# A change to a kernel

A Trainium2 kernel in raw Bass. Each change is traced through the code before it is run; then its result is given, and at the end why.

## The inputs

The reference program's inputs, by name, type and shape:

~~~text
x: float32 [8, 64, 512]
ctx_1024: float32 [8, 1601, 512]
L0_xattn_Wq: float32 [512, 512]
L0_xattn_bq: float32 [512]
L0_xattn_Wk: float32 [512, 512]
L0_xattn_bk: float32 [512]
L0_xattn_Wv: float32 [512, 512]
L0_xattn_bv: float32 [512]
L0_attn_Wq: float32 [512, 512]
L0_attn_Wk: float32 [512, 512]
L0_attn_Wv: float32 [512, 512]
L0_attn_gq: float32 [32]
L0_attn_gk: float32 [32]
L0_attn_Wo: float32 [512, 512]
L0_attn_bo: float32 [512]
L0_attn_ln_w: float32 [512]
L0_attn_ln_b: float32 [512]
L0_ffn_gate_w: float32 [8, 512]
L0_ffn_w_gate: float32 [8, 256, 512]
L0_ffn_w_up: float32 [8, 256, 512]
L0_ffn_w_down: float32 [8, 512, 256]
~~~

## The kernel

This version passes the check below. Parts that the changes do not touch are left out, as marked.

~~~python
from contextlib import ExitStack
import concourse.bass as bass
from concourse import mybir
B, S, D = 8, 64, 512
KEYS = 1601
P = 128
DC = D // P
PAIRS = B // 2
FULL = KEYS // P
TAIL = KEYS - FULL * P
KT = FULL + 1
GT = 2
GROUPS = -(-KT // GT)
CHUNKS = [(0, 4), (4, 8), (8, FULL), (FULL, KT)]
NCH = len(CHUNKS)
HEADS, HD = 16, 32
HPC = P // HD
THRESH, SHARP = 0.29514, 15.0
EPS = 1e-5
NORM_EPS = 1e-12
E, I = 8, 256
IC = I // P
SLOTS = P
EROWS = 512
MAXR = -(-EROWS // SLOTS)
OWN = 2
NVEC = 4
ROWV = 2 * D + 2 * HD
STEPS = ("sum", "on", "y", "norm", "a2", "v", "q", "graw", "k", "kT", "turn", "align0", "align1", "gT", "col", "o", "hnorm", "h", "route", "rank")
BY_SCORES = {0: ("sum",), 1: ("on",), 2: ("y",), 3: ("norm",), 4: ("a2",), 5: ("v",), 6: ("q", "graw", "k"), 7: ("kT",), 8: ("turn",),
             10: ("align0", "align1"), 12: ("gT",), 13: ("col",)}
BY_MAX = ("o",)
BY_SUMS = {1: ("hnorm", "h"), 2: ("route",), 3: ("rank",)}
LAST_SCORES = {0: ("sum",), 1: ("on",), 2: ("y",), 3: ("norm",), 5: ("a2",), 6: ("v",), 8: ("q", "graw")}
LAST_MAX = ("k",)
LAST_SUMS = {0: ("kT",), 2: ("turn",)}
_B, _L = PAIRS - 2, PAIRS - 1
ENDING = ((_L, "sum"), (_B, "align0"), (_B, "align1"), (_L, "on"), (_B, "gT"), (_B, "col"), (_L, "y"), (_L, "norm"), (_B, "o"),
# ... lines 39 to 41 left out
MAX_AT = {5: 0, 9: 1, 13: 2}
MOVES = KT + NCH // 2
AFTER = dict(zip(STEPS, STEPS[1:] + ("end",)))
LINKS = {"sum": 1, "y": 2, "q": 1, "k": 1, "o": 2, "route": 5, "rank": 2}
LINK_AT = {}
ATT_LINKS = 0
# ... lines 48 to 50 left out
LINK_AT["end"] = ATT_LINKS
SOFT_LINKS = NCH + 2
COUNT_LINKS = 3
ROUND_LINKS = 3 + E
def program(nc, A):
    f32, f16, i32 = mybir.dt.float32, mybir.dt.float16, mybir.dt.int32
    ALU, ACT, AX = mybir.AluOpType, mybir.ActivationFunctionType, mybir.AxisListType
    scale = float(D) ** -0.5
    ctx = ExitStack()
    with ctx:
        def sb(name, shape, dt=f32):
            return ctx.enter_context(nc.sbuf_tensor(name + "_sb", shape, dt))
        def sem(name):
            return ctx.enter_context(nc.semaphore(name))
        CTX = sb("CTX", [P, 2 * KT * D])
        ctxb = CTX[:, :].rearrange("p (k t d) -> p k t d", k=2, t=KT)
        CT = sb("CT", [P, 2 * 2 * DC * GT * P])
        ctxT = CT[:, :].rearrange("p (a k c n) -> p a k c n", a=2, k=2, c=DC)
        iotaS = CT[:, 0:E * SLOTS]
        PR = sb("PR", [P, KEYS + KT * P])
        prow = PR[:, 0:KEYS]
        probs = PR[:, KEYS:KEYS + KT * P].rearrange("p (t q) -> p t q", t=KT)
        pick = PR[:, 0:PAIRS * E * SLOTS // 2].bitcast(f16).rearrange("p (a n) -> p a n", a=PAIRS)
        QK = sb("QK", [P, DC * B * S])
        qk = QK[:, :].rearrange("p (c n) -> p c n", c=DC)
# ... lines 76 to 78 left out
        WV = sb("WV", [P, DC * D])
        wv = WV[:, :].rearrange("p (c n) -> p c n", c=DC)
        AW = sb("AW", [P, 3 * DC * D])
        awq, awk, awv = (AW[:, i * DC * D:(i + 1) * DC * D].rearrange("p (c n) -> p c n", c=DC) for i in range(3))
        AO = sb("AO", [P, DC * D])
        awo = AO[:, :].rearrange("p (c n) -> p c n", c=DC)
        WQK = sb("WQK", [P, 2 * DC * D])
        wq = WQK[:, 0:DC * D].rearrange("p (c n) -> p c n", c=DC)
# ... lines 87 to 89 left out
        XW = DC * 2 * I + IC * D
        FF = sb("FF", [P, OWN * XW])
        xall = AW[:, 0:PAIRS * D].rearrange("p (a d) -> p a d", a=PAIRS)
        xn = AW[:, PAIRS * D:2 * PAIRS * D].rearrange("p (a d) -> p a d", a=PAIRS)
        xnT = AW[:, 2 * PAIRS * D:3 * PAIRS * D].rearrange("p (c n) -> p c n", c=DC)
        qpT = AO[:, :].rearrange("p (c n) -> p c n", c=DC)
# ... lines 96 to 102 left out
        def tile(name):
            return sb(name, [P, D])
        qcur = sb("qcur", [P, DC, P])
# ... lines 106 to 117 left out
        vec = sb("vec", [P, NVEC, DC])
# ... lines 119 to 121 left out
        before = sb("before", [P, P], f16)
        ones16 = sb("ones16", [P, P], f16)
        token = sb("token", [P, PAIRS], f16)
# ... lines 125 to 130 left out
        call = sb("call", [P, PAIRS])
        ccur = sb("ccur", [P, 1])
# ... lines 133 to 142 left out
        onehot = sb("onehot", [P, E], f16)
        onesum = sb("onesum", [P, E], f16)
        slot = sb("slot", [P, PAIRS])
        cnt = sb("cnt", [P, 16])
# ... lines 147 to 149 left out
        tok = sb("tok", [SLOTS, 3, E])
        idxg = sb("idxg", [SLOTS, E], i32)
        idxs = sb("idxs", [SLOTS, E], i32)
        def bank(name, n=1):
            return ctx.enter_context(nc.psum_tensor(name, [P, n * 512], f32))
        TR = [bank("TR0"), bank("TR1")]
        SC = bank("SC", 3)
        ST = bank("ST")
        AB = [bank("A0"), bank("A1")]
        def is_last(p):
            return isinstance(p, int) and p == PAIRS - 1
        def places_of(p):
            if is_last(p):
                return x1_l, vs_l, rawT_l, normT_l, XR_l, TR[0], TR[1]
            return x1_own, vs_own, rawT_own, normT_own, XR_own, AB[0], AB[1]
        def gate_up(e):
            return AB[e % 2][:, 0:2 * IC * SLOTS].rearrange("p (m n) -> p m n", m=2 * IC)
        chunk_scores = [SC[:, lo * P:hi * P] for lo, hi in CHUNKS[:-1]] + [ST[:, 0:TAIL]]
        down_bank = [SC[:, 0:D], SC[:, D:2 * D]]
        scratch = nc.dram_tensor("rows", (B * S, 2 * D), f32, kind="Internal").ap()
        names = """passed x_in0 x_in1 wq_in wkT_in vec_in rowv_in wv_in aq_in ak_in av_in awo_in gwT_in
            half_made part_made const_made bias_made ln0_eps ln0_pow xn_made xnT_turned xnT_act xnT_dve
            qp_made qp_moved qk_made qk_moved c_made c_moved gmul gred masks_zeroed
            qcur_made turned0 turned1 moved0 moved1 scored shift_made exp_made pv_chunk rsum_made on_made on_turned pvt_made
            x_loaded xbv_made y_made x1_made x1b_made var1 pow1
            a2_made ratio_made a2_turned rawT_made normT_made v_made v_moved q_made q_sq ssq powq qh_made
            k_made k_sq ssk powk k_moved graw_made graw_moved gates_made vp_made q_turned qmask_act qmask_dve
            k_turned kT_made al_made scaled_made res_made resbd_made col_made gq_made gq_turned gqT_made cgT_made
            o_made x2_made var3 pow3 h_made h_turned hT_made lg_made top_made en_made hot_made
            xr_made xr_free rank_made sum_hot slot_made iota_made count_made rounds_made
            pick_made tok_made idx_made x_turned xT_moved gu_made gate_made act_made y2_made yout_made
            pro_chain soft_chain att_chain round_chain""".split()
        s = {n: sem(n) for n in names}
        s_ctx = [[sem(f"ctx_in{k}{c}") for c in range(NCH)] for k in range(2)]
# ... lines 184 to 187 left out
        def earlier(eng, name, n):
            if not isinstance(n, int) or n > 0:
                eng.wait_ge(s[name], n)
        def earlier_last(eng, name, n):
            if isinstance(n, int) and n > 0:
                eng.wait_ge(s[name], n)
        def settle(eng):
            eng.sem_inc(s["passed"], 1)
        def turned_bank(bank):
            return bank[:, :].rearrange("p (c n) -> p c n", c=DC)
        def move_keys(eng, copy, p, k, t):
            if t >= KT:
                return
            grp, w = t // GT, P if t < FULL else TAIL
            eng.wait_ge(s[f"turned{k}"], MOVES * p + t + 1)
            earlier(eng, "scored", GROUPS * p + (grp - 1 if grp else 0))
            copy(ctxT[:, grp % 2, k, :, (t % GT) * P:(t % GT) * P + w], turned_bank(TR[k])[:, :, 0:w]).then_inc(s[f"moved{k}"], 1)
        def move_numerators(eng, copy, p, c):
            lo, hi = CHUNKS[c]
            w = P if c < NCH - 1 else TAIL
            eng.wait_ge(s[f"turned{c % 2}"], MOVES * p + KT + c // 2 + 1)
            copy(probs[0:w, lo:hi, :], TR[c % 2][0:w, 0:(hi - lo) * P].rearrange("p (t q) -> p t q", q=P)).then_inc(s[f"moved{c % 2}"], 1)
        @block.sync
        def _(sp):
            def load_ctx(b, k, c):
                lo, hi = CHUNKS[c]
                if c < NCH - 1:
                    src = A["ctx"][bass.ds(b, 1), 0:FULL * P, :].rearrange("a (p t) d -> p (a t) d", t=FULL)[:, lo:hi, :]
                    sp.dma_start(ctxb[:, k, lo:hi, :], src).then_inc(s_ctx[k][c], 16)
                else:
                    src = A["ctx"][bass.ds(b, 1), FULL * P:KEYS, :].rearrange("a p d -> p (a d)")
                    sp.dma_start(ctxb[0:TAIL, k, FULL, :], src).then_inc(s_ctx[k][c], 16)
            def load_pair(p):
                for c in range(NCH):
                    earlier(sp, "pv_chunk", NCH * (p - 1) + c + 1)
                    for k in range(2):
                        load_ctx(2 * p + k, k, c)
            def load_weight(dst, name, signal):
                sp.dma_start(dst, A[name].rearrange("(c p) n -> p c n", p=P)).then_inc(s[signal], 16)
            def load_expert(e):
                sp.dma_start(wgu[e], A["wgu"][e]).then_inc(s_w[e], 16)
                sp.dma_start(wdn[e], A["wdn"][e]).then_inc(s_w[e], 16)
            def load_x(p):
                earlier(sp, "x1_made", p)
                sp.dma_start(xrow[:, :], A["x"][bass.ds(p * P, P), :]).then_inc(s["x_loaded"], 16)
            def store_rows(p):
                sp.wait_ge(s["xr_made"], p + 1)
                sp.dma_start(scratch[bass.ds(p * P, P), :], places_of(p)[4][:, :]).then_inc(s["xr_free"], 16)
            sp.sem_inc(s["xr_free"], 16)
            for i in range(2):
                sp.dma_start(xall[:, 2 * i:2 * i + 2, :], A["x"][2 * i * P:(2 * i + 2) * P, :].rearrange("(a p) d -> p a d", p=P)).then_inc(s[f"x_in{i}"], 16)
            load_weight(wq, "wq", "wq_in")
            load_weight(wkT, "wkT", "wkT_in")
            load_x(0)
            load_pair(0)
            load_weight(wv, "wv", "wv_in")
            sp.wait_ge(s["qk_made"], DC)
            sp.wait_ge(s["c_made"], 1)
            load_weight(awq, "awq", "aq_in")
            load_weight(awk, "awk", "ak_in")
            load_weight(awv, "awv", "av_in")
            load_weight(awo, "awo", "awo_in")
            load_pair(1)
            for e in range(OWN):
                load_expert(e)
            with sp.Fori(1, PAIRS - 1) as p:
                load_x(p)
                load_pair(p + 1)
                store_rows(p - 1)
            load_x(PAIRS - 1)
            sp.wait_ge(s["pv_chunk"], NCH * PAIRS)
            for e in range(OWN, OWN + 4):
                load_expert(e)
            sp.wait_ge(s["y_made"], PAIRS)
            load_expert(OWN + 4)
            sp.wait_ge(s["col_made"], PAIRS)
            load_expert(E - 1)
            store_rows(PAIRS - 2)
            store_rows(PAIRS - 1)
            sp.wait_ge(s["xr_free"], 16 * PAIRS + 16)
        @block.gpsimd
        def _(pool):
# ... lines 270 to 286 left out
            g.iota(token[:], pattern=[[P, PAIRS]], base=1, channel_multiplier=1,
                   allow_small_or_imprecise_dtypes=True).then_inc(s["const_made"], 1)
            pool.dma_start(vec[:], A["vec"]).then_inc(s["vec_in"], 16)
            pool.dma_start(rowv[:], A["rowv"].partition_broadcast(P)).then_inc(s["rowv_in"], 16)
            pool.dma_start(gwT[:], A["gwT"]).then_inc(s["gwT_in"], 16)
            for i in range(2):
                pool.wait_ge(s["ln0_eps"], i + 1)
                g.tensor_tensor(rstd[:, 2 * i:2 * i + 2], rstd[:, 2 * i:2 * i + 2], nhalf[:, 0:2], ALU.pow).then_inc(s["ln0_pow"], 1)
            def pair_inputs(p):
                pool.wait_ge(s["qk_moved"], DC)
                pool.wait_ge(s["c_moved"], 1)
                earlier(pool, "scored", GROUPS * p)
                earlier(pool, "shift_made", p)
                g.tensor_copy(qcur[:], qk[:, :, bass.ds(p * P, P)]).then_inc(s["qcur_made"], 1)
                g.tensor_copy(ccur[:], call[:, bass.ds(p, 1)]).then_inc(s["qcur_made"], 1)
            def add_bv(p):
                pool.wait_ge(s["x_loaded"], 16 * p + 16)
                g.tensor_tensor(xrow[:], xrow[:], bv, ALU.add).then_inc(s["xbv_made"], 1)
            def attention(p, step):
                x1, vs, rawT, normT, XR, A0, A1 = places_of(p)
                if step == "norm":
                    pool.wait_ge(s["half_made"], 3)
                    pool.wait_ge(s["var1"], 3 * p + 3)
                    g.tensor_tensor(rstd[:, 0:3], rstd[:, 0:3], halves[:], ALU.pow).then_inc(s["pow1"], 1)
                elif step == "a2":
                    pool.wait_ge(s["a2_made"], p + 1)
                    g.tensor_tensor(x1[:, :], x1[:, :], bo, ALU.add).then_inc(s["x1b_made"], 1)
                elif step == "q":
                    pool.wait_ge(s["ssq"], p + 1)
                    g.tensor_tensor(rn[:, 0:HEADS], ss[:, 0:HEADS], nhalf[:, 0:HEADS], ALU.pow).then_inc(s["powq"], 1)
                elif step == "k":
                    pool.wait_ge(s["ssk"], p + 1)
                    g.tensor_tensor(rn[:, HEADS:], ss[:, HEADS:], nhalf[:, HEADS:], ALU.pow).then_inc(s["powk"], 1)
                elif step == "turn":
                    pool.wait_ge(s["gates_made"], p + 1)
                    pool.wait_ge(s["v_moved"], p + 1)
                    v3 = vs[:, :].rearrange("p (h d) -> p h d", h=HEADS)
                    g.tensor_tensor(v3, v3, gates[:, HEADS:].unsqueeze(2).to_broadcast([P, HEADS, HD]), ALU.mult).then_inc(s["vp_made"], 1)
                elif step == "hnorm":
                    pool.wait_ge(s["var3"], p + 1)
                    g.tensor_tensor(rstd[:, 3:4], rstd[:, 3:4], nhalf[:, 0:1], ALU.pow).then_inc(s["pow3"], 1)
                elif step == "rank":
                    pool.wait_ge(s["rank_made"], p + 1)
                    g.tensor_tensor(onesum[:], onesum[:], onehot[:], ALU.add).then_inc(s["sum_hot"], 1)
            pair_inputs(0)
            pool.wait_ge(s["rowv_in"], 16)
            pool.wait_ge(s["aq_in"], 16)
            pool.wait_ge(s["ak_in"], 16)
            for n in range(2 * DC):
# ... lines 336 to 338 left out
                if n >= 2:
                    pool.wait_ge(s["gred"], n - 1)
                g.tensor_tensor((sq, kh)[n % 2][:, :].rearrange("p (h d) -> p h d", h=HEADS), w, gv, ALU.mult).then_inc(s["gmul"], 1)
            pool.wait_ge(s["qk_made"], DC)
            g.memset(WQK[:], 0.0).then_inc(s["masks_zeroed"], 1)
            with pool.Fori(1, PAIRS - 1) as p:
                pair_inputs(p)
                add_bv(p - 1)
                for step in STEPS:
                    attention(p - 1, step)
            pair_inputs(PAIRS - 1)
            add_bv(PAIRS - 2)
            for step in STEPS[:STEPS.index("turn") + 1]:
                attention(PAIRS - 2, step)
            add_bv(PAIRS - 1)
            pool.wait_ge(s["scored"], GROUPS * PAIRS)
            g.iota(iotaS.rearrange("p (e i) -> p e i", e=E), pattern=[[EROWS, E], [1, SLOTS]], base=0, **loose).then_inc(s["iota_made"], 1)
            for p, step in ENDING:
                attention(p, step)
            pool.wait_ge(s["rounds_made"], 1)
            nr = pool.value_load(rounds[0:1, 0:1], min_val=1, max_val=MAXR)
            pool.wait_ge(s["xr_free"], 16 * PAIRS + 16)
            with pool.Fori(0, nr) as r:
                pool.wait_ge(s["idx_made"], 2 * r + 2)
                settle(pool)
                for e in range(E):
                    g.indirect_dma_start(out=got[e], out_offset=None, in_=scratch[:, :],
                                         in_offset=bass.IndirectOffsetOnAxis(ap=idxg[:, e:e + 1], axis=0)).then_inc(s_got[e], 16)
                for e in range(E):
                    pool.wait_ge(s["yout_made"], E * r + e + 1)
                    settle(pool)
                    g.indirect_dma_start(out=A["out"][:, :], out_offset=bass.IndirectOffsetOnAxis(ap=idxs[:, e:e + 1], axis=0),
                                         in_=yout[e % 2][0:SLOTS, :], in_offset=None,
                                         bounds_check=B * S - 1, oob_is_err=False).then_inc(s_stored[e % 2], 16)
                for i in range(2):
                    pool.wait_ge(s_stored[i], 16 * (E // 2) * (r + 1))
                settle(pool)
        @block.scalar
        def _(act):
            a = nc.scalar
            for t in range(0, PAIRS, 2):
                act.wait_ge(s["xnT_turned"], t + 1)
                a.copy(xnT[:, :, t * P:(t + 1) * P], turned_bank(TR[0])).then_inc(s["xnT_act"], 1)
            act.wait_ge(s["vec_in"], 16)
            for m in range(DC):
                act.wait_ge(s["qp_made"], m + 1)
                a.activation(qpT[:, m, :], AB[m % 2][:, :], ACT.Identity, bias=vec[:, 0, m:m + 1]).then_inc(s["qp_moved"], 1)
            for m in range(DC):
                act.wait_ge(s["qk_made"], m + 1)
                a.copy(qk[:, m, :], AB[m % 2][:, :]).then_inc(s["qk_moved"], 1)
            act.wait_ge(s["c_made"], 1)
            a.copy(call[:], ST[:, 0:PAIRS]).then_inc(s["c_moved"], 1)
            def exponentials(p):
                act.wait_ge(s["shift_made"], p + 1)
                earlier(act, "pv_chunk", NCH * p)
                for c, (lo, hi) in enumerate(CHUNKS):
                    keys = slice(lo * P, min(hi * P, KEYS))
                    a.activation(prow[:, keys], chunk_scores[c], ACT.Exp, bias=mx[:, NCH + 2:NCH + 3], scale=scale,
                                 accum_out=esum[:, c:c + 1]).then_inc(s["exp_made"], 1)
            def attention(p, step):
                x1, vs, rawT, normT, XR, A0, A1 = places_of(p)
                if step == "sum":
                    act.wait_ge(s["rsum_made"], p + 1)
                    act.wait_ge(s["pv_chunk"], NCH * (p + 1))
                    a.activation(on[:], ST[:, :], ACT.Identity, scale=esum[:, NCH + 1:NCH + 2]).then_inc(s["on_made"], 1)
                elif step == "on":
                    act.wait_ge(s["on_turned"], p + 1)
                    a.copy(rawT[:, :, :], turned_bank(A1)).then_inc(s["pvt_made"], 1)
                elif step == "a2":
                    act.wait_ge(s["a2_turned"], p + 1)
                    a.copy(rawT[:, :, :], turned_bank(A1)).then_inc(s["rawT_made"], 1)
                elif step == "v":
                    act.wait_ge(s["v_made"], p + 1)
                    act.wait_ge(s["ratio_made"], p + 1)
                    a.activation(vs[:, :], A0[:, :], ACT.Identity, scale=ratio[:, 0:1]).then_inc(s["v_moved"], 1)
                elif step == "q":
                    act.wait_ge(s["q_made"], p + 1)
                    a.activation(sq[:], A1[:, :], ACT.Square).then_inc(s["q_sq"], 1)
                elif step == "k":
                    act.wait_ge(s["k_made"], p + 1)
                    a.copy(kh[:], A0[:, :]).then_inc(s["k_moved"], 1)
                    act.wait_ge(s["ssq"], p + 1)
                    a.activation(sq[:], A0[:, :], ACT.Square).then_inc(s["k_sq"], 1)
                elif step == "graw":
                    act.wait_ge(s["graw_made"], p + 1)
                    a.copy(graw[:], ST[:, 0:2 * HEADS]).then_inc(s["graw_moved"], 1)
                elif step == "kT":
                    act.wait_ge(s["k_turned"], p + 1)
                    a.copy(rawT[:, :, :], turned_bank(A0)).then_inc(s["kT_made"], 1)
                elif step == "turn":
                    act.wait_ge(s["q_turned"], p + 1)
                    for j in range(2):
                        q = slice(HD * j, HD * (j + 1))
                        a.copy(qmask[q, :, j, :], turned_bank(A1)[q, :, :]).then_inc(s["qmask_act"], 1)
                    act.wait_ge(s["gates_made"], p + 1)
                    a.copy(gq[:, :].rearrange("p (h d) -> p h d", h=HEADS),
                           gates[:, 0:HEADS].unsqueeze(2).to_broadcast([P, HEADS, HD])).then_inc(s["gq_made"], 1)
                elif step in ("align0", "align1"):
                    half = int(step[-1])
                    act.wait_ge(s["scaled_made"], 2 * p + half + 1)
                    a.activation(res[:, 2 * half:2 * half + 2, :], res[:, 2 * half:2 * half + 2, :], ACT.Tanh,
                                 scale=SHARP / 2, bias=tbias[:, 0:1]).then_inc(s["res_made"], 1)
                elif step == "gT":
                    act.wait_ge(s["gq_turned"], p + 1)
                    a.copy(gqT, turned_bank(A1)).then_inc(s["gqT_made"], 1)
                elif step == "h":
                    act.wait_ge(s["h_turned"], p + 1)
                    a.copy(normT[:, :, :], turned_bank(A1)).then_inc(s["hT_made"], 1)
                elif step == "route":
                    act.wait_ge(s["top_made"], p + 1)
                    a.activation(sm[:, 2:3], sm[:, 0:1], ACT.Exp, scale=-1.0).then_inc(s["en_made"], 1)
            act.wait_ge(s["bias_made"], 1)
            for t in range(KT):
                move_keys(act, a.copy, 0, 0, t)
            exponentials(0)
            for c in range(0, NCH, 2):
                move_numerators(act, a.copy, 0, c)
            def pair(p, by_scores, by_max, by_sums):
# ... lines 457 to 485 left out
        def _(dve):
            v = nc.vector
            def linker(name, base):
                n = [0]
                def step(ins, settled=False):
                    n[0] += 1
                    ins.then_inc(s[name], 1)
                    dve.wait_ge(s[name], base + n[0])
                    if settled:
                        settle(dve)
                return step, n
# ... lines 497 to 510 left out
                v.tensor_copy(xnT[:, :, t * P:(t + 1) * P], turned_bank(TR[1])).then_inc(s["xnT_dve"], 1)
            def maximum(p, c):
                link, _ = linker("soft_chain", SOFT_LINKS * p + c)
                dve.wait_ge(s["scored"], GROUPS * p + min(CHUNKS[c][1] // GT, GROUPS - 1) + (c == NCH - 1))
                link(v.tensor_reduce(mx[:, c:c + 1], chunk_scores[c], AX.X, ALU.max))
            def shift(p):
                maximum(p, NCH - 1)
                link, n = linker("soft_chain", SOFT_LINKS * p + NCH)
                link(v.tensor_reduce(mx[:, NCH:NCH + 1], mx[:, 0:NCH], AX.X, ALU.max))
                dve.wait_ge(s["qcur_made"], 2 * p + 2)
                link(v.tensor_tensor(mx[:, NCH + 1:NCH + 2], mx[:, NCH:NCH + 1], ccur[:], ALU.add))
                v.tensor_scalar(mx[:, NCH + 2:NCH + 3], mx[:, NCH + 1:NCH + 2], ccur[:, 0:1], -scale, ALU.subtract, ALU.mult).then_inc(s["shift_made"], 1)
                assert n[0] + NCH == SOFT_LINKS
            def heads(x):
                return x[:, :].rearrange("p (h d) -> p h d", h=HEADS)
            links_made = [ATT_LINKS * (PAIRS - 2)]
            def attention(p, step):
                x1, vs, rawT, normT, XR, A0, A1 = places_of(p)
                def start(k):
                    return linker("att_chain", links_made[0] if isinstance(p, int) else ATT_LINKS * p + LINK_AT[k])
                def statistics(link, x, i):
                    link(v.bn_stats(st[:, i, :], x), settled=True)
                    link(v.bn_aggr(mv[:, i, :], st[:, i, :]))
# ... lines 534 to 620 left out
                elif step == "rank":
                    dve.wait_ge(s["rank_made"], p + 1)
                    link(v.tensor_tensor(rt[:, 1, :], A1[:, 0:E], ebase[:], ALU.add))
                    link(v.tensor_tensor(rt[:, 1, :], rt[:, 1, :], onehot[:], ALU.mult))
                    v.tensor_reduce(slot[:, bass.ds(p, 1)], rt[:, 1, :], AX.X, ALU.add).then_inc(s["slot_made"], 1)
                    dve.wait_ge(s["sum_hot"], p + 1)
                assert LINK_AT[step] + n[0] == LINK_AT[AFTER[step]]
                if isinstance(p, int):
                    links_made[0] += n[0]
            def choose(i):
                v.tensor_scalar(pick[:, i, :], iotaS, slot[:, i:i + 1], None, ALU.is_equal).then_inc(s["pick_made"], 1)
            dve.wait_ge(s["const_made"], 8)
            dve.wait_ge(s["vec_in"], 16)
# ... lines 634 to 668 left out
            for p, step in ENDING:
# ... lines 670 to 676 left out
                elif (p, step) == (PAIRS - 1, "hnorm"):
                    dve.wait_ge(s["slot_made"], PAIRS - 1)
                    choose(PAIRS - 2)
            dve.wait_ge(s["slot_made"], PAIRS)
            choose(PAIRS - 1)
            link, n = linker("round_chain", 0)
            dve.wait_ge(s["count_made"], 1)
            link(v.tensor_reduce(cnt[:, 0:1], AB[0][:, 0:E], AX.X, ALU.max))
            link(v.tensor_scalar(cnt[:, 2:2 + MAXR - 1], limits[:], cnt[:, 0:1], None, ALU.is_lt))
            link(v.tensor_reduce(cnt[:, 1:2], cnt[:, 2:2 + MAXR - 1], AX.X, ALU.add))
            v.tensor_scalar(rounds[0:1, 0:1], cnt[0:1, 1:2], 1.0, None, ALU.add).then_inc(s["rounds_made"], 1)
            assert n[0] == COUNT_LINKS
            dve.wait_ge(s["rounds_made"], 1)
            nr = dve.value_load(rounds[0:1, 0:1], min_val=1, max_val=MAXR)
            with dve.Fori(0, nr) as r:
                link, n = linker("round_chain", COUNT_LINKS + ROUND_LINKS * r)
                dve.wait_ge(s["tok_made"], r + 1)
                link(v.tensor_scalar(tok[:, 0, :], ST[0:SLOTS, 0:E], 0.0, 2.0 * B * S, ALU.is_equal, ALU.mult))
                v.tensor_scalar(idxg[:], ST[0:SLOTS, 0:E], -1.0, 0.0, ALU.add, ALU.max).then_inc(s["idx_made"], 1)
                link(v.tensor_scalar(tok[:, 1, :], ST[0:SLOTS, 0:E], -1.0, None, ALU.add))
                v.tensor_tensor(idxs[:], tok[:, 0, :], tok[:, 1, :], ALU.add).then_inc(s["idx_made"], 1)
                dve.wait_ge(s["pick_made"], PAIRS * r + PAIRS)
                link(v.tensor_scalar(slot[:], slot[:], float(-SLOTS), None, ALU.add))
                def move_x(e):
                    dve.wait_ge(s["x_turned"], E * r + e + 1)
                    if e >= 2:
                        dve.wait_ge(s["gu_made"], E * r + e - 1)
                    v.tensor_copy(xsT[:, e % 2, :, :], TR[e % 2][:, 0:DC * SLOTS].rearrange("p (c n) -> p c n", c=DC)).then_inc(s["xT_moved"], 1)
                def finish(e):
                    dve.wait_ge(s["y2_made"], E * r + e + 1)
                    if e >= 2:
                        dve.wait_ge(s_stored[e % 2], 16 * ((E // 2) * r + e // 2))
                    v.tensor_tensor(yout[e % 2][0:SLOTS, :], down_bank[e % 2][0:SLOTS, :], got[e][:, D:], ALU.add).then_inc(s["yout_made"], 1)
# ... lines 710 to 726 left out
        def _(pe):
            t_ = nc.tensor
            pe.wait_ge(s["const_made"], 8)
            def turn_rows(bank, rows, n, w=P):
                for c in range(DC):
                    last = t_.transpose(bank[:, c * w:c * w + n], rows[:, c * P:(c + 1) * P], ident[0:n, 0:n])
                return last
            def project(bank, left, right):
                for c in range(DC):
                    last = t_.matmul(bank[:, :], left[:, c, :], right[:, c, :], start=(c == 0), stop=(c == DC - 1))
                return last
            for t in range(PAIRS):
                pe.wait_ge(s["xn_made"], t + 1)
                earlier(pe, ("xnT_act", "xnT_dve")[t % 2], t // 2)
                turn_rows(TR[t % 2], xn[:, t, :], P).then_inc(s["xnT_turned"], 1)
            pe.wait_ge(s["wq_in"], 16)
            pe.wait_ge(s["xnT_act"], PAIRS // 2)
            pe.wait_ge(s["xnT_dve"], PAIRS // 2)
            for m in range(DC):
                earlier(pe, "qp_moved", m - 1)
                for c in range(DC):
                    last = t_.matmul(AB[m % 2][:, :], wq[:, c, m * P:(m + 1) * P], xnT[:, c, :], start=(c == 0), stop=(c == DC - 1))
                last.then_inc(s["qp_made"], 1)
            pe.wait_ge(s["wkT_in"], 16)
            pe.wait_ge(s["qp_moved"], DC)
            for m in range(DC):
                earlier(pe, "qk_moved", m - 1)
                for c in range(DC):
                    last = t_.matmul(AB[m % 2][:, :], wkT[:, c, m * P:(m + 1) * P], qpT[:, c, :], start=(c == 0), stop=(c == DC - 1))
                last.then_inc(s["qk_made"], 1)
            pe.wait_ge(s["vec_in"], 16)
            for p in range(PAIRS):
                for c in range(DC):
                    last = t_.matmul(ST[:, p:p + 1], qpT[:, c, p * P:(p + 1) * P], vec[:, 1, c:c + 1], start=(c == 0), stop=(c == DC - 1))
            last.then_inc(s["c_made"], 1)
            def turn_keys(p, t):
                if t >= KT:
                    return
                w = P if t < FULL else TAIL
                for k in range(2):
                    for c, (lo, _) in enumerate(CHUNKS):
                        if t == lo:
                            pe.wait_ge(s_ctx[k][c], 16 * p + 16)
                    earlier(pe, f"moved{k}", MOVES * p + t)
                    turn_rows(TR[k], ctxb[0:w, k, t, :], w, P).then_inc(s[f"turned{k}"], 1)
            def score(p, grp, half):
                lo, n = grp * GT, GT * P if grp < GROUPS - 1 else TAIL
                if half == 0:
                    for k in range(2):
                        pe.wait_ge(s[f"moved{k}"], MOVES * p + min(lo + GT, KT))
                    if grp == 0:
                        pe.wait_ge(s["qcur_made"], 2 * p + 2)
                        earlier(pe, "exp_made", NCH * p)
                    if grp == GROUPS - 1:
                        earlier(pe, "graw_moved", p)
                        if isinstance(p, int) and p == 0:
                            pe.wait_ge(s["c_moved"], 1)
                out = SC[:, lo * P:lo * P + n] if grp < GROUPS - 1 else ST[:, 0:n]
                for c in range(2 * half, 2 * half + 2):
                    for k in range(2):
# ... lines 787 to 790 left out
            def turn_numerators(p, c):
                lo, hi = CHUNKS[c]
                pe.wait_ge(s["exp_made"], NCH * p + c + 1)
                pe.wait_ge(s[f"moved{c % 2}"], MOVES * p + KT + c // 2)
                for t in range(lo, hi):
                    w = P if t < FULL else TAIL
                    last = t_.transpose(TR[c % 2][0:w, (t - lo) * P:(t - lo + 1) * P], prow[:, t * P:t * P + w], ident[:, :])
                last.then_inc(s[f"turned{c % 2}"], 1)
            def weigh(p, c):
                lo, hi = CHUNKS[c]
                pe.wait_ge(s[f"moved{c % 2}"], MOVES * p + KT + c // 2 + 1)
                if c == 0:
                    pe.wait_ge(s["exp_made"], NCH * (p + 1))
                for t in range(lo, hi):
                    w = P if t < FULL else TAIL
                    for k in range(2):
                        q = slice(k * S, (k + 1) * S)
                        last = t_.matmul(ST[q, :], probs[0:w, t, q], ctxb[0:w, k, t, :], start=(t == 0), stop=(t == KT - 1))
                last.then_inc(s["pv_chunk"], 1)
            def attention(p, step):
# ... lines 811 to 880 left out
                elif step == "rank":
                    pe.wait_ge(s["hot_made"], p + 1)
                    earlier_last(pe, "sum_hot", p)
                    t_.matmul(A1[:, 0:E], before[:], onehot[:], start=True, stop=False)
                    t_.matmul(A1[:, 0:E], ones16[:], onesum[:], start=False, stop=True).then_inc(s["rank_made"], 1)
            def scores(p, by_scores):
                turn_keys(p, 0)
                turn_keys(p, 1)
                for u in range(2 * GROUPS):
                    for step in by_scores.get(u, ()):
                        attention(p - 1, step)
                    turn_keys(p, GT + u)
                    score(p, u // 2, u % 2)
            def sums(p, by_max, by_sums):
                for step in by_max:
                    attention(p - 1, step)
                turn_numerators(p, 0)
                for c in range(NCH):
                    if c + 1 < NCH:
                        turn_numerators(p, c + 1)
                    for step in by_sums.get(c, ()):
                        attention(p - 1, step)
                    weigh(p, c)
            scores(0, {})
            sums(0, (), {})
            with pe.Fori(1, PAIRS - 1) as p:
                scores(p, BY_SCORES)
                sums(p, BY_MAX, BY_SUMS)
            scores(PAIRS - 1, LAST_SCORES)
            sums(PAIRS - 1, LAST_MAX, LAST_SUMS)
            for p, step in ENDING:
                attention(p, step)
            pe.wait_ge(s["sum_hot"], PAIRS)
            pe.wait_ge(s["slot_made"], PAIRS)
            t_.matmul(AB[0][:, 0:E], ones16[:], onesum[:], start=True, stop=True).then_inc(s["count_made"], 1)
            pe.wait_ge(s["rounds_made"], 1)
            nr = pe.value_load(rounds[0:1, 0:1], min_val=1, max_val=MAXR)
            with pe.Fori(0, nr) as r:
                pe.wait_ge(s["pick_made"], PAIRS * r + PAIRS)
                for e in range(E):
                    for i in range(PAIRS):
                        last = t_.matmul(ST[0:SLOTS, e:e + 1], pick[:, i, e * SLOTS:(e + 1) * SLOTS], token[:, i:i + 1],
                                         start=(i == 0), stop=(i == PAIRS - 1))
                last.then_inc(s["tok_made"], 1)
                def turn_x(e):
                    pe.wait_ge(s_got[e], 16 * r + 16)
                    if e >= 2:
                        pe.wait_ge(s["xT_moved"], E * r + e - 1)
                    turn_rows(TR[e % 2], got[e], SLOTS, SLOTS).then_inc(s["x_turned"], 1)
                def down(e):
                    pe.wait_ge(s["act_made"], E * r + e + 1)
                    if e >= 2:
                        pe.wait_ge(s["yout_made"], E * r + e - 1)
                    for c in range(IC):
                        last = t_.matmul(down_bank[e % 2][0:SLOTS, :], hact[:, e % 2, c, :], wdn[e][:, c, :],
                                         start=(c == 0), stop=(c == IC - 1))
                    last.then_inc(s["y2_made"], 1)
                turn_x(0)
                for e in range(E):
                    if e + 1 < E:
                        turn_x(e + 1)
                    pe.wait_ge(s_w[e], 32)
                    pe.wait_ge(s["xT_moved"], E * r + e + 1)
                    if e >= 2:
                        pe.wait_ge(s["act_made"], E * r + e - 1)
                    for m in range(2 * IC):
                        for c in range(DC):
# ... lines 948 to 953 left out
def kernel(**inputs):
# ... lines 955 to 958 left out
    def column(v):
        return v.reshape(DC, P).T
# ... lines 961 to 975 left out
    A = {k: nc.dram_tensor(k, v.shape, mybir.dt.from_np(v.dtype), kind="ExternalInput").ap() for k, v in arrays.items()}
    A["out"] = nc.dram_tensor("out", (B * S, D), mybir.dt.float32, kind="ExternalOutput").ap()
# ... lines 978 to 981 left out
~~~

## The check

Each version is built for the chip and then run in the instruction-level simulator with its race detector on. The run must end, and the outputs must be finite and agree with the reference within bounds. A version can fail by a data race, a semaphore race, a deadlock, NaN or inf, wrong values, a read of memory that it has not written, or a refusal by the build. The simulator fills memory that was never written with NaN and refuses most reads of bytes that still belong to an earlier tile.

## Change 1, to the kernel above

~~~diff
--- before.py
+++ after.py
@@ -51,7 +51,7 @@
 LINK_AT["end"] = ATT_LINKS
 SOFT_LINKS = NCH + 2
 COUNT_LINKS = 3
-ROUND_LINKS = 3 + E
+ROUND_LINKS = 4 + E
 def program(nc, A):
     f32, f16, i32 = mybir.dt.float32, mybir.dt.float16, mybir.dt.int32
     ALU, ACT, AX = mybir.AluOpType, mybir.ActivationFunctionType, mybir.AxisListType
@@ -170,14 +170,14 @@
         names = """passed x_in0 x_in1 wq_in wkT_in vec_in rowv_in wv_in aq_in ak_in av_in awo_in gwT_in
             half_made part_made const_made bias_made ln0_eps ln0_pow xn_made xnT_turned xnT_act xnT_dve
             qp_made qp_moved qk_made qk_moved c_made c_moved gmul gred masks_zeroed
-            qcur_made turned0 turned1 moved0 moved1 scored shift_made exp_made pv_chunk rsum_made on_made on_turned pvt_made
+            qcur_made ccur_made turned0 turned1 moved0 moved1 scored shift_made exp_made pv_chunk rsum_made on_made on_turned pvt_made
             x_loaded xbv_made y_made x1_made x1b_made var1 pow1
             a2_made ratio_made a2_turned rawT_made normT_made v_made v_moved q_made q_sq ssq powq qh_made
             k_made k_sq ssk powk k_moved graw_made graw_moved gates_made vp_made q_turned qmask_act qmask_dve
             k_turned kT_made al_made scaled_made res_made resbd_made col_made gq_made gq_turned gqT_made cgT_made
             o_made x2_made var3 pow3 h_made h_turned hT_made lg_made top_made en_made hot_made
             xr_made xr_free rank_made sum_hot slot_made iota_made count_made rounds_made
-            pick_made tok_made idx_made x_turned xT_moved gu_made gate_made act_made y2_made yout_made
+            pick_made tok_made idxg_made idxs_made x_turned xT_moved gu_made gate_made act_made y2_made yout_made
             pro_chain soft_chain att_chain round_chain""".split()
         s = {n: sem(n) for n in names}
         s_ctx = [[sem(f"ctx_in{k}{c}") for c in range(NCH)] for k in range(2)]
@@ -241,11 +241,12 @@
             load_x(0)
             load_pair(0)
             load_weight(wv, "wv", "wv_in")
-            sp.wait_ge(s["qk_made"], DC)
-            sp.wait_ge(s["c_made"], 1)
+            sp.wait_ge(s["qp_made"], 2 * DC)
             load_weight(awq, "awq", "aq_in")
             load_weight(awk, "awk", "ak_in")
             load_weight(awv, "awv", "av_in")
+            sp.wait_ge(s["qk_made"], DC)
+            sp.wait_ge(s["c_made"], 1)
             load_weight(awo, "awo", "awo_in")
             load_pair(1)
             for e in range(OWN):
@@ -292,13 +293,14 @@
             for i in range(2):
                 pool.wait_ge(s["ln0_eps"], i + 1)
                 g.tensor_tensor(rstd[:, 2 * i:2 * i + 2], rstd[:, 2 * i:2 * i + 2], nhalf[:, 0:2], ALU.pow).then_inc(s["ln0_pow"], 1)
-            def pair_inputs(p):
+            def pair_queries(p):
                 pool.wait_ge(s["qk_moved"], DC)
+                earlier(pool, "scored", GROUPS * p)
+                g.tensor_copy(qcur[:], qk[:, :, bass.ds(p * P, P)]).then_inc(s["qcur_made"], 1)
+            def pair_bias(p):
                 pool.wait_ge(s["c_moved"], 1)
-                earlier(pool, "scored", GROUPS * p)
                 earlier(pool, "shift_made", p)
-                g.tensor_copy(qcur[:], qk[:, :, bass.ds(p * P, P)]).then_inc(s["qcur_made"], 1)
-                g.tensor_copy(ccur[:], call[:, bass.ds(p, 1)]).then_inc(s["qcur_made"], 1)
+                g.tensor_copy(ccur[:], call[:, bass.ds(p, 1)]).then_inc(s["ccur_made"], 1)
             def add_bv(p):
                 pool.wait_ge(s["x_loaded"], 16 * p + 16)
                 g.tensor_tensor(xrow[:], xrow[:], bv, ALU.add).then_inc(s["xbv_made"], 1)
@@ -328,7 +330,7 @@
                 elif step == "rank":
                     pool.wait_ge(s["rank_made"], p + 1)
                     g.tensor_tensor(onesum[:], onesum[:], onehot[:], ALU.add).then_inc(s["sum_hot"], 1)
-            pair_inputs(0)
+            pair_queries(0)
             pool.wait_ge(s["rowv_in"], 16)
             pool.wait_ge(s["aq_in"], 16)
             pool.wait_ge(s["ak_in"], 16)
@@ -341,12 +343,15 @@
                 g.tensor_tensor((sq, kh)[n % 2][:, :].rearrange("p (h d) -> p h d", h=HEADS), w, gv, ALU.mult).then_inc(s["gmul"], 1)
             pool.wait_ge(s["qk_made"], DC)
             g.memset(WQK[:], 0.0).then_inc(s["masks_zeroed"], 1)
+            pair_bias(0)
             with pool.Fori(1, PAIRS - 1) as p:
-                pair_inputs(p)
+                pair_queries(p)
+                pair_bias(p)
                 add_bv(p - 1)
                 for step in STEPS:
                     attention(p - 1, step)
-            pair_inputs(PAIRS - 1)
+            pair_queries(PAIRS - 1)
+            pair_bias(PAIRS - 1)
             add_bv(PAIRS - 2)
             for step in STEPS[:STEPS.index("turn") + 1]:
                 attention(PAIRS - 2, step)
@@ -359,12 +364,14 @@
             nr = pool.value_load(rounds[0:1, 0:1], min_val=1, max_val=MAXR)
             pool.wait_ge(s["xr_free"], 16 * PAIRS + 16)
             with pool.Fori(0, nr) as r:
-                pool.wait_ge(s["idx_made"], 2 * r + 2)
+                pool.wait_ge(s["idxg_made"], r + 1)
                 settle(pool)
                 for e in range(E):
                     g.indirect_dma_start(out=got[e], out_offset=None, in_=scratch[:, :],
                                          in_offset=bass.IndirectOffsetOnAxis(ap=idxg[:, e:e + 1], axis=0)).then_inc(s_got[e], 16)
                 for e in range(E):
+                    if e == 0:
+                        pool.wait_ge(s["idxs_made"], r + 1)
                     pool.wait_ge(s["yout_made"], E * r + e + 1)
                     settle(pool)
                     g.indirect_dma_start(out=A["out"][:, :], out_offset=bass.IndirectOffsetOnAxis(ap=idxs[:, e:e + 1], axis=0),
@@ -376,18 +383,17 @@
         @block.scalar
         def _(act):
             a = nc.scalar
-            for t in range(0, PAIRS, 2):
-                act.wait_ge(s["xnT_turned"], t + 1)
-                a.copy(xnT[:, :, t * P:(t + 1) * P], turned_bank(TR[0])).then_inc(s["xnT_act"], 1)
             act.wait_ge(s["vec_in"], 16)
-            for m in range(DC):
-                act.wait_ge(s["qp_made"], m + 1)
-                a.activation(qpT[:, m, :], AB[m % 2][:, :], ACT.Identity, bias=vec[:, 0, m:m + 1]).then_inc(s["qp_moved"], 1)
+            for half in range(2):
+                act.wait_ge(s["xnT_turned"], 2 * half + 1)
+                a.copy(xnT[:, :, 2 * P * half:2 * P * half + P], turned_bank(TR[0])).then_inc(s["xnT_act"], 1)
+                for m in range(DC):
+                    act.wait_ge(s["qp_made"], DC * half + m + 1)
+                    a.activation(qpT[:, m, 2 * P * half:2 * P * (half + 1)], AB[m % 2][:, 0:2 * P], ACT.Identity,
+                                 bias=vec[:, 0, m:m + 1]).then_inc(s["qp_moved"], 1)
             for m in range(DC):
                 act.wait_ge(s["qk_made"], m + 1)
                 a.copy(qk[:, m, :], AB[m % 2][:, :]).then_inc(s["qk_moved"], 1)
-            act.wait_ge(s["c_made"], 1)
-            a.copy(call[:], ST[:, 0:PAIRS]).then_inc(s["c_moved"], 1)
             def exponentials(p):
                 act.wait_ge(s["shift_made"], p + 1)
                 earlier(act, "pv_chunk", NCH * p)
@@ -450,6 +456,8 @@
             act.wait_ge(s["bias_made"], 1)
             for t in range(KT):
                 move_keys(act, a.copy, 0, 0, t)
+            act.wait_ge(s["c_made"], 1)
+            a.copy(call[:], AB[0][:, 0:PAIRS]).then_inc(s["c_moved"], 1)
             exponentials(0)
             for c in range(0, NCH, 2):
                 move_numerators(act, a.copy, 0, c)
@@ -517,7 +525,7 @@
                 maximum(p, NCH - 1)
                 link, n = linker("soft_chain", SOFT_LINKS * p + NCH)
                 link(v.tensor_reduce(mx[:, NCH:NCH + 1], mx[:, 0:NCH], AX.X, ALU.max))
-                dve.wait_ge(s["qcur_made"], 2 * p + 2)
+                dve.wait_ge(s["ccur_made"], p + 1)
                 link(v.tensor_tensor(mx[:, NCH + 1:NCH + 2], mx[:, NCH:NCH + 1], ccur[:], ALU.add))
                 v.tensor_scalar(mx[:, NCH + 2:NCH + 3], mx[:, NCH + 1:NCH + 2], ccur[:, 0:1], -scale, ALU.subtract, ALU.mult).then_inc(s["shift_made"], 1)
                 assert n[0] + NCH == SOFT_LINKS
@@ -681,7 +689,7 @@
             choose(PAIRS - 1)
             link, n = linker("round_chain", 0)
             dve.wait_ge(s["count_made"], 1)
-            link(v.tensor_reduce(cnt[:, 0:1], AB[0][:, 0:E], AX.X, ALU.max))
+            link(v.tensor_reduce(cnt[:, 0:1], AB[1][:, 0:E], AX.X, ALU.max))
             link(v.tensor_scalar(cnt[:, 2:2 + MAXR - 1], limits[:], cnt[:, 0:1], None, ALU.is_lt))
             link(v.tensor_reduce(cnt[:, 1:2], cnt[:, 2:2 + MAXR - 1], AX.X, ALU.add))
             v.tensor_scalar(rounds[0:1, 0:1], cnt[0:1, 1:2], 1.0, None, ALU.add).then_inc(s["rounds_made"], 1)
@@ -691,10 +699,11 @@
             with dve.Fori(0, nr) as r:
                 link, n = linker("round_chain", COUNT_LINKS + ROUND_LINKS * r)
                 dve.wait_ge(s["tok_made"], r + 1)
-                link(v.tensor_scalar(tok[:, 0, :], ST[0:SLOTS, 0:E], 0.0, 2.0 * B * S, ALU.is_equal, ALU.mult))
-                v.tensor_scalar(idxg[:], ST[0:SLOTS, 0:E], -1.0, 0.0, ALU.add, ALU.max).then_inc(s["idx_made"], 1)
-                link(v.tensor_scalar(tok[:, 1, :], ST[0:SLOTS, 0:E], -1.0, None, ALU.add))
-                v.tensor_tensor(idxs[:], tok[:, 0, :], tok[:, 1, :], ALU.add).then_inc(s["idx_made"], 1)
+                link(v.tensor_reduce(tok[:, 2, :], ST[0:SLOTS, 0:PAIRS * E].rearrange("p (i e) -> p e i", i=PAIRS), AX.X, ALU.add))
+                v.tensor_scalar(idxg[:], tok[:, 2, :], -1.0, 0.0, ALU.add, ALU.max).then_inc(s["idxg_made"], 1)
+                link(v.tensor_scalar(tok[:, 0, :], tok[:, 2, :], 0.0, 2.0 * B * S, ALU.is_equal, ALU.mult))
+                link(v.tensor_scalar(tok[:, 1, :], tok[:, 2, :], -1.0, None, ALU.add))
+                v.tensor_tensor(idxs[:], tok[:, 0, :], tok[:, 1, :], ALU.add).then_inc(s["idxs_made"], 1)
                 dve.wait_ge(s["pick_made"], PAIRS * r + PAIRS)
                 link(v.tensor_scalar(slot[:], slot[:], float(-SLOTS), None, ALU.add))
                 def move_x(e):
@@ -735,30 +744,29 @@
                 for c in range(DC):
                     last = t_.matmul(bank[:, :], left[:, c, :], right[:, c, :], start=(c == 0), stop=(c == DC - 1))
                 return last
-            for t in range(PAIRS):
+            def turn_x0(t):
                 pe.wait_ge(s["xn_made"], t + 1)
                 earlier(pe, ("xnT_act", "xnT_dve")[t % 2], t // 2)
                 turn_rows(TR[t % 2], xn[:, t, :], P).then_inc(s["xnT_turned"], 1)
             pe.wait_ge(s["wq_in"], 16)
-            pe.wait_ge(s["xnT_act"], PAIRS // 2)
-            pe.wait_ge(s["xnT_dve"], PAIRS // 2)
-            for m in range(DC):
-                earlier(pe, "qp_moved", m - 1)
-                for c in range(DC):
-                    last = t_.matmul(AB[m % 2][:, :], wq[:, c, m * P:(m + 1) * P], xnT[:, c, :], start=(c == 0), stop=(c == DC - 1))
-                last.then_inc(s["qp_made"], 1)
+            for half in range(2):
+                for u in range(2):
+                    turn_x0(2 * half + u)
+                pe.wait_ge(s["xnT_act"], half + 1)
+                pe.wait_ge(s["xnT_dve"], half + 1)
+                for m in range(DC):
+                    earlier(pe, "qp_moved", DC * half + m - 1)
+                    for c in range(DC):
+                        last = t_.matmul(AB[m % 2][:, 0:2 * P], wq[:, c, m * P:(m + 1) * P], xnT[:, c, 2 * P * half:2 * P * (half + 1)],
+                                         start=(c == 0), stop=(c == DC - 1))
+                    last.then_inc(s["qp_made"], 1)
             pe.wait_ge(s["wkT_in"], 16)
-            pe.wait_ge(s["qp_moved"], DC)
+            pe.wait_ge(s["qp_moved"], 2 * DC)
             for m in range(DC):
                 earlier(pe, "qk_moved", m - 1)
                 for c in range(DC):
                     last = t_.matmul(AB[m % 2][:, :], wkT[:, c, m * P:(m + 1) * P], qpT[:, c, :], start=(c == 0), stop=(c == DC - 1))
                 last.then_inc(s["qk_made"], 1)
-            pe.wait_ge(s["vec_in"], 16)
-            for p in range(PAIRS):
-                for c in range(DC):
-                    last = t_.matmul(ST[:, p:p + 1], qpT[:, c, p * P:(p + 1) * P], vec[:, 1, c:c + 1], start=(c == 0), stop=(c == DC - 1))
-            last.then_inc(s["c_made"], 1)
             def turn_keys(p, t):
                 if t >= KT:
                     return
@@ -775,12 +783,10 @@
                     for k in range(2):
                         pe.wait_ge(s[f"moved{k}"], MOVES * p + min(lo + GT, KT))
                     if grp == 0:
-                        pe.wait_ge(s["qcur_made"], 2 * p + 2)
+                        pe.wait_ge(s["qcur_made"], p + 1)
                         earlier(pe, "exp_made", NCH * p)
                     if grp == GROUPS - 1:
                         earlier(pe, "graw_moved", p)
-                        if isinstance(p, int) and p == 0:
-                            pe.wait_ge(s["c_moved"], 1)
                 out = SC[:, lo * P:lo * P + n] if grp < GROUPS - 1 else ST[:, 0:n]
                 for c in range(2 * half, 2 * half + 2):
                     for k in range(2):
@@ -883,6 +889,9 @@
                     earlier_last(pe, "sum_hot", p)
                     t_.matmul(A1[:, 0:E], before[:], onehot[:], start=True, stop=False)
                     t_.matmul(A1[:, 0:E], ones16[:], onesum[:], start=False, stop=True).then_inc(s["rank_made"], 1)
+                    if is_last(p):
+                        t_.matmul(AB[1][:, 0:E], ones16[:], onesum[:], start=True, stop=False)
+                        t_.matmul(AB[1][:, 0:E], ones16[:], onehot[:], start=False, stop=True).then_inc(s["count_made"], 1)
             def scores(p, by_scores):
                 turn_keys(p, 0)
                 turn_keys(p, 1)
@@ -902,26 +911,33 @@
                         attention(p - 1, step)
                     weigh(p, c)
             scores(0, {})
+            pe.wait_ge(s["vec_in"], 16)
+            for p in range(PAIRS):
+                for c in range(DC):
+                    last = t_.matmul(AB[0][:, p:p + 1], qpT[:, c, p * P:(p + 1) * P], vec[:, 1, c:c + 1], start=(c == 0), stop=(c == DC - 1))
+            last.then_inc(s["c_made"], 1)
             sums(0, (), {})
             with pe.Fori(1, PAIRS - 1) as p:
                 scores(p, BY_SCORES)
                 sums(p, BY_MAX, BY_SUMS)
             scores(PAIRS - 1, LAST_SCORES)
             sums(PAIRS - 1, LAST_MAX, LAST_SUMS)
+            def find_tokens(r, i):
+                pe.wait_ge(s["pick_made"], PAIRS * r + i + 1)
+                for e in range(E):
+                    last = t_.matmul(ST[0:SLOTS, i * E + e:i * E + e + 1], pick[:, i, e * SLOTS:(e + 1) * SLOTS], token[:, i:i + 1],
+                                     start=True, stop=True)
+                if i == PAIRS - 1:
+                    last.then_inc(s["tok_made"], 1)
             for p, step in ENDING:
                 attention(p, step)
-            pe.wait_ge(s["sum_hot"], PAIRS)
-            pe.wait_ge(s["slot_made"], PAIRS)
-            t_.matmul(AB[0][:, 0:E], ones16[:], onesum[:], start=True, stop=True).then_inc(s["count_made"], 1)
+                if (p, step) == (PAIRS - 1, "route"):
+                    for i in range(PAIRS - 1):
+                        find_tokens(0, i)
+            find_tokens(0, PAIRS - 1)
             pe.wait_ge(s["rounds_made"], 1)
             nr = pe.value_load(rounds[0:1, 0:1], min_val=1, max_val=MAXR)
             with pe.Fori(0, nr) as r:
-                pe.wait_ge(s["pick_made"], PAIRS * r + PAIRS)
-                for e in range(E):
-                    for i in range(PAIRS):
-                        last = t_.matmul(ST[0:SLOTS, e:e + 1], pick[:, i, e * SLOTS:(e + 1) * SLOTS], token[:, i:i + 1],
-                                         start=(i == 0), stop=(i == PAIRS - 1))
-                last.then_inc(s["tok_made"], 1)
                 def turn_x(e):
                     pe.wait_ge(s_got[e], 16 * r + 16)
                     if e >= 2:
@@ -939,6 +955,10 @@
                 for e in range(E):
                     if e + 1 < E:
                         turn_x(e + 1)
+                    if e >= E - PAIRS:
+                        if e == E - PAIRS:
+                            pe.wait_ge(s["idxs_made"], r + 1)
+                        find_tokens(r + 1, e - (E - PAIRS))
                     pe.wait_ge(s_w[e], 32)
                     pe.wait_ge(s["xT_moved"], E * r + e + 1)
                     if e >= 2:
~~~

### Trace

1. Hunks in diff order.
 - `ROUND_LINKS` goes from 3+E to 4+E (`round_chain`).
 - Semaphores `ccur_made`, `idxg_made` and `idxs_made` are added; `idx_made` is removed.
 - Sync: awq/awk/awv wait for `qp_made` 8; awo waits for `qk_made` and `c_made`.
 - Pool: `pair_inputs` splits into `pair_queries` (`qcur`) and `pair_bias` (`ccur`); `pair_bias(0)` follows the WQK memset. Pool round waits change.
 - Scalar: the projection runs in two halves; `call` is copied from AB[0] after the key moves.
 - Vector: `shift` waits on `ccur_made`; the count is read from AB[1]; tokens are reduced from ST[:, 0:32] into `tok[:, 2, :]`.
 - Tensor: transposes and projection in halves; c into AB[0] after `scores(0, {})`; count matmuls inside the last `rank`; `find_tokens` in the ending and inside rounds.

2. Halved projection: is AB or TR overwritten early? In half 0, m=0 and m=1 need nothing, and m=2 waits `qp_moved` 1. In half 1, m=0 waits `DC * half + m - 1` = 3, which is the move of the previous m=2 in AB[0]; m=1 waits 4, m=2 waits 5 and m=3 waits 6. For TR, `turn_x0(2)` waits `xnT_act` 1 and `turn_x0(3)` waits `xnT_dve` 1. Scalar waits `xnT_turned` 1 and then 3, so it takes tiles 0 and 2. The 256-column output fits one bank. The following qk loop waits `qp_moved` 8. Closed.

3. Weight loads over xall, xn and xnT. `qp_made` 8 comes after the last matmul on xnT, which follows every transpose of xn and so every `xn_made`. No reader of AW from the prologue remains. awo covers qpT, whose readers are the qk and c matmuls; `qk_made` 4 and `c_made` 1 cover both. `c_made` needs pair 0's context, which Sync issued before this wait. Closed.

4. c in AB[0]. The last earlier reader is Scalar's qk copy with m=2. PE passed `qcur_made` 1 in `score(0, 0, 0)`, and Pool gives that after `qk_moved` 4. Each column is a complete start-to-stop group before the next column's start clears the written bits, so no partial sum is lost. Scalar copies `call` before `exponentials(0)`, and PE waits `exp_made` before later attention uses AB[0]. ST no longer holds c, so removing `c_moved` from the first score exposes nothing. Closed.

5. Could moving `ccur` close a cycle? Pool reaches `pair_bias(0)` only after eight gmul steps, which wait up to `gred` 7. Vector's `shift(0)` waits `ccur_made` 1. Whether Vector makes gred before `shift(0)` lies in left-out lines, so this stays open without weight. For later pairs, `qcur_made` p+1 and `ccur_made` p+1 match one increment per pair, and `ccur` is guarded by `shift_made` p.

6. Index calculation. The reduction views [P, 32] as (i e) to (e i) and writes `tok[:, 2, :]`, eight columns, within `tok`'s shape [SLOTS, 3, E]. Its link waits before `idxg` reads it. Links printed in this stretch number four (reduce, tok 0, tok 1, slot) against three before, so 4+E agrees with one added link. Pool gathers after `idxg_made` r+1, and its first scatter waits `idxs_made` r+1. VectorE may read ST from PSUM, with one tensor input. Closed.

7. `find_tokens` and ST. Each i writes columns 8i to 8i+7, all 32 columns before `tok_made`. In a round, PE waits `idxs_made` r+1 at e=4 before overwriting ST, so Vector's read is finished. In the ending, `pick_made` 3 comes after Vector's `choose(PAIRS - 2)`, placed after the last pair's hnorm. Which bank `route` writes is left out, as is the place of the in-round `choose` calls, so neither is judged.

8. The AB[1] count, bank side. The previous pair's rank used A1 = AB[1], and Vector read it before `slot_made` 3. Vector waits for that before `choose(PAIRS - 2)`, and PE waited `pick_made` 3 in `find_tokens(0, 2)` after the last route. AB[1] is free of that reader by the last rank. The last pair's A1 is TR[1], a different bank. Closed.

9. The count's operands. The removed block carried `pe.wait_ge(s["sum_hot"], PAIRS)`, after which `onesum` held all four pairs. The new one adds `onesum` of three pairs and the last `onehot`, with `earlier_last(pe, "sum_hot", p)` giving `sum_hot` 3. Arithmetically these agree. Is `onesum` stable while the new matmul reads it? For p = 3 PE issues:
 - `before` with `onehot`;
 - `ones16` with `onesum`, incrementing `rank_made` to 4;
 - `t_.matmul(AB[1][:, 0:E], ones16[:], onesum[:], start=True, stop=False)`;
 - `ones16` with `onehot`, incrementing `count_made`.

10. Pool's matching step is `pool.wait_ge(s["rank_made"], p + 1)` followed by `g.tensor_tensor(onesum[:], onesum[:], onehot[:], ALU.add)`. At p = 3 it wakes at `rank_made` 4, the completion of the second matmul, and rewrites `onesum` in place. The third matmul also reads `onesum`, after the one that signals. No wait of Pool names `count_made`, and PE does not wait for `sum_hot` 4. Does Pool skip the last pair? The printed `rank` branch has no such test, and the old PE wait for `sum_hot` 4 shows that the fourth addition takes place.

11. Could queue order still separate them? PE's own order puts matmul three after matmul two, but Pool is released by matmul two alone. The Trainium skill, in its architecture overview, states that engines run in parallel and synchronise only through semaphores. The read and the write of the same 8 fp16 columns on all 128 partitions are therefore unordered. For p below 3 the last `onesum` read carries the signal itself, so only the last pair has the fault. Were Pool first, the last pair would be counted twice, raising the maximum and perhaps the rounds.

12. Weighing. The unordered read and write of `onesum` is in printed lines and is met in every run, whatever the timing, because no semaphore joins the two sides. The hidden places in steps 5 and 7 could only matter as hangs and have no printed support. The other moves close. The forecast is that the race detector reports `onesum` between PE's count matmul and Pool's addition.

Verdict before the run: it fails with a data race (chance of passing: 6 in 100).

### Result

The version failed with a data race.

~~~text
RaceCondition: Single-core race (core 0)
WRITE(onesum_sb) without proper synchronization with prior op READ(onesum_sb) which is PE instruction #1213, but this WRITE is only synchronized with PE instructions through #1212.
Prior Instruction I-2965 :  PE Matmult out=[dt.float32@A1_set:[[512, 128], [1, 8]]] in=[dt.float16@onesum_sb_set:[[8, 128], [1, 8]], dt.float16@ones16_sb_set:[[128, 128], [1, 128]]] start_tensor_calc=True stop_tensor_calc=False tile_size=(128, 128) tile_position=(0, 0) 
Current Instruction I-341 :  PL TensorTensor wait:S[rank_made]>=4 out=[dt.float16@onesum_sb_set:[[8, 128], [1, 8]]] in=[dt.float16@onesum_sb_set:[[8, 128], [1, 8]], dt.float16@onehot_sb_set:[[8, 128], [1, 8]]] op=AluOpType.add  update:S[sum_hot]++1
~~~

## Trying a fix

Steps 9 to 11 found it: PE #1213 is the `AB[1]` matmul reading `onesum`, and Pool's I-341 rewrites `onesum` after `rank_made` 4, hence PE #1212 only. Pool's last addition needs `count_made` 1, whose matmul follows that read; waiting there leaves PE's order alone.

~~~diff
--- before.py
+++ after.py
@@ -330,4 +330,6 @@
                 elif step == "rank":
                     pool.wait_ge(s["rank_made"], p + 1)
+                    if is_last(p):
+                        pool.wait_ge(s["count_made"], 1)
                     g.tensor_tensor(onesum[:], onesum[:], onehot[:], ALU.add).then_inc(s["sum_hot"], 1)
             pair_queries(0)
~~~

The last addition now starts only after the matmul that gives `count_made`, and PE queues it behind the read of `onesum`, so the pair is ordered. No cycle appears: PE issues both count matmuls without waiting for `sum_hot` 4, and Vector's own wait for `count_made` is unchanged. The in-round `choose` calls in left-out lines remain the main risk, because `find_tokens(r + 1, ...)` waits for their `pick_made` from e=4. Chance of passing: 85 in 100.

The patched version passed the check.

The pass confirms that waiting for `count_made` 1 orders Pool's last addition behind the read of `onesum`; the patched version was not run on a chip. It cures the fault. It gives up the overlap of that addition with the closing `onehot` matmul, which does not read `onesum`. Another place is PE's last `rank`, with the count matmuls put ahead of the one that raises `rank_made`; that order was not run.

## Why change 1 failed

The rule, from the message and the Trainium skill's architecture overview, is that engines are ordered only through semaphores. In the kernel before the change, PE waited `sum_hot` for `PAIRS` before its count matmul, so the last addition came first and the count read its result.

On a chip the two accesses are unordered too. The output harm is not settled: a late read can only overcount the last pair. An extra round would find empty slots, whose `idxs` of 1023 lie beyond `bounds_check=B * S - 1`; not run.

The trace in hindsight. The forecast was right, and steps 10 and 11 decided it.

Step 5 is false in one number: "which wait up to `gred` 7". The code waits `n - 1` for `n` up to 7, so the highest wait is 6; the verdict did not rest on it. Step 12 also says too much with "could only matter as hangs": the bank that `route` writes, left open in step 7, could have mattered as an overwrite, and the verdict did not rest on that either. Step 11 is too firm with "raising the maximum": counting the last pair twice leaves the maximum unchanged if that pair sends the busiest expert no token and no other expert overtakes it. The cause does not rest on that.

Steps 5 and 7 left the `gred` order, the bank of `route` and the in-round `choose` calls open because their lines are left out. The failing run does not settle all of them: it reached the last `rank`, so the `gred` order closes no cycle, but it had not reached the rounds. The patched version's pass shows no fault there in the simulator.

To carry over. When a read is added or moved ahead of another engine's write to the same memory, check that the writer is ordered after this new last read, directly or through other waits, and not merely after an earlier read that carries the semaphore.
